# A change to a kernel

A Trainium2 kernel in raw Bass. Each change is traced through the code before it is run; then its result is given, and at the end why.

## The inputs

The reference program's inputs, by name, type and shape:

~~~text
x: float32 [1, 512, 1024]
ctx_2048: float32 [1, 8192, 1024]
mask_BxSxS2_ff0: float32 [1, 512, 8192]
L0_xattn_Wq: float32 [1024, 1024]
L0_xattn_bq: float32 [1024]
L0_xattn_Wk: float32 [1024, 1024]
L0_xattn_bk: float32 [1024]
L0_xattn_Wv: float32 [1024, 1024]
L0_xattn_bv: float32 [1024]
L0_attn_Wq: float32 [1024, 1024]
L0_attn_Wk: float32 [1024, 256]
L0_attn_Wv: float32 [1024, 256]
L0_attn_Wproj: float32 [1024, 1024]
L0_attn_q_gain: float32 [16]
L0_attn_q_A: float32 [1024, 16]
L0_attn_q_B: float32 [16, 1024]
L0_attn_k_A: float32 [1024, 16]
L0_attn_k_B: float32 [16, 256]
L0_attn_v_A: float32 [1024, 16]
L0_attn_v_B: float32 [16, 256]
L0_attn_p_A: float32 [1024, 16]
L0_attn_p_B: float32 [16, 1024]
L0_ffn_router_weight: float32 [16, 1024]
L0_ffn_e_bias: float32 [16]
L0_ffn_w_up: float32 [16, 1024, 512]
L0_ffn_w_down: float32 [16, 512, 1024]
L0_ffn_shared_up: float32 [1024, 2048]
L0_ffn_shared_down: float32 [2048, 1024]
~~~

## The kernel

This version passes the check below. Parts that the changes do not touch are left out, as marked.

~~~python
from contextlib import ExitStack
import numpy as np
import concourse.bass as bass
from concourse import mybir
F32 = mybir.dt.float32
F32R = mybir.dt.float32r
I32 = mybir.dt.int32
ALU = mybir.AluOpType
ACT = mybir.ActivationFunctionType
AX = mybir.AxisListType
P = 128
T = 512
D = 1024
TB = T // P
DB = D // P
W = 512
LN_EPS = 1e-5
def f32(ap):
    return ap.bitcast(F32)
# ... lines 20 to 25 left out
class Memory:
# ... lines 27 to 30 left out
    def psum(self, name, shape, dt=F32, stack=None):
        return (stack or self.stack).enter_context(self.nc.psum_tensor(name, shape, dt))
    def sem(self, name):
        return self.stack.enter_context(self.nc.semaphore(name))
def make_identity(pool, ident, done):
    pool.memset(ident[:, :], 0.0).then_inc(done, 1)
    pool.wait_ge(done, 1)
    pool.affine_select(out=ident[:, :], in_=ident[:, :], compare_op=ALU.not_equal, fill=1.0,
                       base=0, pattern=[[-1, P]], channel_multiplier=1).then_inc(done, 1)
class LayerNorm:
    def __init__(self, m):
        self.bn_done = m.sem("ln_bn_done")
        self.aggr_done = m.sem("ln_aggr_done")
        self.eps_done = m.sem("ln_eps_done")
        self.rstd_done = m.sem("ln_rstd_done")
        self.xn_done = m.sem("ln_xn_done")
    def stats(self, dve, turn, x, stats, mean_var, tb):
        n = TB * turn + tb
        for h in range(2):
            dve.bn_stats(stats[:, tb, h, :], x[:, tb, h * W:(h + 1) * W]).then_inc(self.bn_done, 1)
        dve.wait_ge(self.bn_done, 2 * n + 2)
        dve.bn_aggr(mean_var[:, tb, :], stats[:, tb, :, :]).then_inc(self.aggr_done, 1)
    def rstd(self, pool, turn, mean_var, rstd, consts, tb):
        n = TB * turn + tb
        pool.wait_ge(self.aggr_done, n + 1)
        pool.tensor_tensor(rstd[:, tb:tb + 1], mean_var[:, tb, 1:2], consts[:, 0:1],
                           ALU.add).then_inc(self.eps_done, 1)
        pool.wait_ge(self.eps_done, n + 1)
        pool.tensor_tensor(rstd[:, tb:tb + 1], rstd[:, tb:tb + 1], consts[:, 1:2],
                           ALU.pow).then_inc(self.rstd_done, 1)
    def norm(self, dve, turn, x, xn, mean_var, rstd, tb):
        dve.wait_ge(self.rstd_done, TB * turn + tb + 1)
        dve.tensor_scalar(xn[:, tb, :], x[:, tb, :], mean_var[:, tb, 0:1],
                          rstd[:, tb:tb + 1], ALU.subtract, ALU.mult).then_inc(self.xn_done, 1)
def cross_projections(nc, m, ins, resid, QT, K, V, raw, at, kv_loaded, ident, ln):
    QT_hi, QT_lo = QT
    K_hi, K_lo = K
    V_hi, V_lo = V
    SCALE = 1.0 / float(np.sqrt(D))
    GROUPS = 6
    HALVES = 2 * GROUPS
    x_loaded = [m.sem(f"a_x_loaded{t}") for t in range(TB)]
    bias_loaded = m.sem("a_bias_loaded")
    w_loaded = [m.sem(f"a_w_loaded{h}") for h in range(2)]
    ident_done = m.sem("a_ident_done")
    consts_done = m.sem("a_consts_done")
    xt_ready, xt_hi_done, xt_lo_done = m.sem("a_xt_ready"), m.sem("a_xt_hi"), m.sem("a_xt_lo")
    w_hi_done, w_split, w_used = m.sem("a_w_hi"), m.sem("a_w_split"), m.sem("a_w_used")
    out_ready, biased, out_hi, out_lo = (m.sem("a_out_ready"), m.sem("a_biased"),
                                         m.sem("a_out_hi"), m.sem("a_out_lo"))
    with ExitStack() as stage:
        sb = lambda *a: m.sb(*a, stack=stage)
        stats = sb("a_stats", [P, TB, 2, 6])
        mean_var = sb("a_mean_var", [P, TB, 2])
        rstd = sb("a_rstd", [P, TB])
        consts = sb("a_consts", [P, 2])
        b_cols = sb("a_b_cols", [P, 2 * DB])
        bv_rows = at("a_bv_rows", [P, D], F32, "s_sb")
        tmp = at("a_tmp", [P, 2, W], F32, "s_sb", 4096)
        bank = m.psum("a_banks", [P, 8, W], stack=stage)
        xT_hi = V_hi[:, 1, :, :].rearrange("p b n -> p (b n)").rearrange("p (e t) -> p e t", t=T)
        xT_lo = V_lo[:, 1, :, :].rearrange("p b n -> p (b n)").rearrange("p (e t) -> p e t", t=T)
        def w_buf(t, w):
            return t[:, 1, 4 * (w % 2):4 * (w % 2) + 4, :]
# ... lines 95 to 150 stand in the diff
                                lhs = [x[:, e, i * P:(i + 1) * P] for x in (xT_hi, xT_lo)]
                                rhs = [w_buf(x, w)[:, j, :] for x in (K_hi, K_lo)]
                            mm = matmul_3pass(bank[:, 4 * (g % 2) + i, :], *lhs, *rhs,
# ... lines 154 to 165 stand in the diff
                        else:
# ... lines 167 to 176 stand in the diff
                                   ACT.Copy).then_inc(xt_hi_done, 1)
                for g in range(GROUPS):
                    if 2 * g + 2 < HALVES:
                        weights_hi(2 * g + 2)
                    for o in range(4 * g, 4 * g + 4):
                        act.wait_ge(biased, o + 1)
                        act.activation(out_tile(o, True), tmp[:, o % 2, :], ACT.Copy).then_inc(out_hi, 1)
                    if 2 * g + 3 < HALVES:
                        weights_hi(2 * g + 3)
# ... lines 186 to 207 stand in the diff
                        weights_lo(2 * g + 2)
                    for o in range(4 * g, 4 * g + 4):
                        i = o % 4
                        dve.wait_ge(out_ready, o + 1)
                        if o >= 2:
# ... lines 213 to 225 stand in the diff
                                          ALU.subtract).then_inc(out_lo, 1)
                    if 2 * g + 3 < HALVES:
                        weights_lo(2 * g + 3)
H, HKV, HD = 16, 4, 64
GROUP = H // HKV
RANK = 16
RMS_EPS = float(np.finfo(np.float32).eps)
MASKED = -1e30
PAIRS = H // 2
UNITS = TB * PAIRS
PIECES = 3 * TB
CHUNKS = 16
STEPS = TB * CHUNKS
SPLITS = STEPS - TB
BODY = 2 * TB
Y_BANK, FILL_BANK = 4, 5
MINC = 2 * T // P
MAXC = (2 * T - 16) // P + 16
AB_SLOTS = (0, 1, 2, 3, 4, 5, 6, 8, 10, 11, 12, 13, 14, 15, 16, 17)
PIECE_SLOTS = {8: 7, 9: 18, 10: 20, 11: 28}
ROWS_SLOTS = {0: 24, 1: 40, 2: 56}
def attention(nc, m, ins, resid, QT, K, V, raw, s_sb, PT, at, kv_loaded, ident, y_dram, ln):
    QT_hi, QT_lo = QT
    K_hi, K_lo = K
    V_hi, V_lo = V
    PT_hi, PT_lo = PT
    names = """masked rowmax newmax stats_ready exp_done pt_ready pt_hi pt_lo pv_ready acc_done sum_done
        kv_hi kv_split recip zeros_done y_cleared scores_ready""".split()
    b = {n: m.sem("b_" + n) for n in names}
    mask_loaded = [m.sem(f"b_mask_loaded{i}") for i in range(4)]
    names = """tab_loaded consts_done causal_done ab_loaded p_loaded table_hi table_split
        xt_ready xt_hi xt_lo w_hi w_split group_done lr_ready lr_hi lr_lo
        out_ready piece_out ms_done rms_done gain_done gained normed cos_done sin_done
        rotated qk_ready qk_read v_step vss vnorm vn_done
        s_ready s_masked s_max s_exp pt_ready pt_act pt_dve y_ready recip_done y_done
        yv dot along y_out ab_ready ab_added add_done""".split()
    s = {n: m.sem("c_" + n) for n in names}
    with ExitStack() as stage:
        sb = lambda *a: m.sb(*a, stack=stage)
# ... lines 265 to 270 left out
        stats, mean_var = sb("c_stats", [P, TB, 2, 6]), sb("c_mean_var", [P, TB, 2])
        rstd, consts = sb("c_rstd", [P, TB]), sb("c_consts", [P, 3])
# ... lines 273 to 278 left out
        bank = m.psum("b_banks", [P, 8, W], stack=stage)
        S_ps, T_ps = bank[:, 0:2, :], bank[:, 2:4, :]
        zeros = at("c_zeros", [P, D], F32, "lr")
        lr_s, lr_lo = at("c_lr_s", [P, T], F32R, "lr"), at("c_lr_lo", [P, T], F32R, "lr", 2048)
        qT, y = at("c_qT", [P, PAIRS, T], F32, "QT_hi"), at("c_y", [P, TB, D], F32, "QT_lo")
        A_raw, A_hi, A_lo = (at("c_A_raw", [P, DB, P], F32, "QT_hi"), at("c_A_hi", [P, DB, P], F32R, "QT_hi", 4096),
                             at("c_A_lo", [P, DB, P], F32R, "QT_hi", 8192))
        B_raw = at("c_B_raw", [P, 3, W], F32, "QT_hi", 12288)
        B = at("c_B", [P, 3, 2, W], F32R, "QT_lo", 4096)
        B_m, B_s = B[:, :, 0, :], B[:, :, 1, :]
        p_s = at("c_p_s", [P, 2, D], F32R, "QT_lo", 4096)
        kT = at("c_kT", [P, HKV, T], F32, "V_hi1")
        lr_hi = at("c_lr_hi", [P, T], F32R, "V_hi1")
        v_sb, vn = at("c_v", [P, TB, HKV * HD], F32, "V_hi1", 8192), at("c_vn", [P, TB, HKV * HD], F32, "V_hi1", 12288)
        piece = at("c_piece", [P, 3, W], F32, "V_lo1")
        sq, cosp = at("c_sq", [P, 2, W], F32, "V_lo1", 6144), at("c_cosp", [P, 2, W], F32, "V_lo1", 10240)
        along = at("c_along", [P, 2, GROUP * HD], F32, "V_lo1", 14336)
        p_sb, pT_sb = at("c_probs", [P, 2, 2, W], F32, "s_sb"), at("c_PT", [P, 2, 2, W], F32, "PT")
        p_raw, p_hi = at("c_p_raw", [P, 2, D], F32, "s_sb"), at("c_p_hi", [P, 2, D], F32R, "PT")
        v_sq = at("c_v_sq", [P, TB * HKV * HD], F32, "PT")
        xT_hi, xT_lo = (x[:, 0, :, :].rearrange("p b n -> p (b n)").rearrange("p (e t) -> p e t", t=T)
                        for x in (V_hi, V_lo))
# ... lines 301 to 303 left out
        def split_tile(hi, u):
            par, q = (u // TB + 1) % 2, u % TB
            k, v = (K_hi, V_hi) if hi else (K_lo, V_lo)
# ... lines 307 to 309 left out
        def raw_tile(u):
            n = W if u % TB < 2 else D
            return raw[:, u % 2, :].rearrange("p (b n) -> p b n", n=n)
        def x_row(t):
            return raw[:, t // 2, (t % 2) * D:(t % 2 + 1) * D]
        def raw_loaded(eng, i, turn):
            eng.wait_ge(kv_loaded[i], 16 * (SPLITS // 2 + turn + 1))
        def w_piece(x, w):
            return x[:, (w // 2) % 2, 4 * (w % 2):4 * (w % 2) + 4, :]
        def w_raw(w):
            return raw[:, w % 2, :].rearrange("p (e n) -> p e n", n=W)
        def xt_tile(x, n):
            t, h = divmod(n % (2 * TB), 2)
# ... lines 323 to 341 left out
        def slot_read(eng, k):
            if k in AB_SLOTS:
                eng.wait_ge(s["ab_added"], AB_SLOTS.index(k) + 1)
                return True
            for j, at_slot in PIECE_SLOTS.items():
                if at_slot == k:
                    eng.wait_ge(s["qk_read"], j + 1)
                    return True
            for t, at_slot in ROWS_SLOTS.items():
                if at_slot == k:
                    eng.wait_ge(s["xt_lo"], 2 * TB + 2 * t + 1)
# ... lines 353 to 364 left out
        with nc.Block() as block:
            @block.sync
            def _(sp):
                def load(base, u):
                    sp.wait_ge(b["kv_split"], base + (u - 1))
                    sp.dma_start(raw[:, u % 2, :], ins["kv"][base + u]).then_inc(kv_loaded[u % 2], 16)
                with sp.Fori(1, SPLITS // 2) as it:
                    for u in range(2):
                        load(it * 2, u)
                def load_weights(w):
                    sp.dma_start(raw[:, w % 2, :], ins["attn_w"][w]).then_inc(kv_loaded[w % 2], 16)
                sp.wait_ge(b["kv_split"], SPLITS)
                load_weights(0)
                load_weights(1)
                for i in range(2):
                    sp.wait_ge(s["w_split"], i + 1)
                    sp.dma_start(raw[:, i, :].rearrange("p (t d) -> p t d", d=D),
                                 ins["x"][2 * i:2 * i + 2].rearrange("t p d -> p t d")).then_inc(kv_loaded[i], 16)
                sp.wait_ge(b["scores_ready"], STEPS)
                sp.dma_start(A_raw[:, :, :], ins["attn_A"]).then_inc(s["ab_loaded"], 16)
                sp.dma_start(B_raw[:, :, :], ins["attn_B"]).then_inc(s["ab_loaded"], 16)
                sp.wait_ge(s["xt_ready"], TB)
                load_weights(2)
                sp.wait_ge(s["xt_ready"], 2 * TB)
                load_weights(3)
                sp.dma_start(p_raw[0:3 * RANK, :, :], ins["attn_p"]).then_inc(s["p_loaded"], 16)
                for w in range(4, 10):
                    sp.wait_ge(s["w_split"], w - 1)
                    load_weights(w)
            @block.gpsimd
            def _(pool):
                for u in range(4):
                    pool.dma_start(s_sb[:, u, :], ins["mask"][u]).then_inc(mask_loaded[u], 16)
                pool.memset(zeros[:, :], 0.0).then_inc(b["zeros_done"], 1)
                pool.dma_start(cos[:, :, :], ins["cos"]).then_inc(s["tab_loaded"], 16)
                pool.dma_start(sin[:, :, :], ins["sin"]).then_inc(s["tab_loaded"], 16)
                pool.dma_start(gain[:, :], ins["gain"].to_broadcast([P, H])).then_inc(s["tab_loaded"], 16)
                pool.dma_start(stack_mask[:, :], ins["stack_mask"]).then_inc(s["tab_loaded"], 16)
                for i, c in enumerate((LN_EPS, -0.5, 0.5)):
                    pool.memset(consts[:, i:i + 1], c).then_inc(s["consts_done"], 1)
# ... lines 405 to 408 left out
                with pool.Fori(1, STEPS // 4) as it:
                    for u in range(4):
                        pool.wait_ge(b["pt_ready"], it * 4 + (u - 3))
                        pool.dma_start(s_sb[:, u, :], ins["mask"][it * 4 + u]).then_inc(mask_loaded[u], 16)
                pool.wait_ge(s["consts_done"], 3)
                for t in range(TB):
                    ln.rstd(pool, 1, mean_var, rstd, consts, t)
                pool.wait_ge(s["tab_loaded"], 64)
                def root(j):
# ... lines 418 to 422 left out
                    pool.tensor_tensor(ms[:, j % 3, 0:n], ms[:, j % 3, 0:n],
                                       consts[:, 1:2].to_broadcast([P, n]), ALU.pow).then_inc(s["rms_done"], 1)
                def turn_by_sin(j):
                    t, n = j % TB, heads(j)
                    pool.wait_ge(s["normed"], j + 1)
                    for k in range(2):
                        pool.tensor_tensor(half(sq, j, 2, k), half(piece, j, 3, 1 - k),
                                           sin[:, t, :].unsqueeze(1).to_broadcast([P, n, 32]),
                                           ALU.mult).then_inc(s["sin_done"], 1)
                def quarter(q):
                    t, g = divmod(q, HKV)
                    rows = along[:, q % 2, :].rearrange("p (a d) -> p a d", d=HD)
                    unit = vn[:, t, g * HD:(g + 1) * HD].unsqueeze(1).to_broadcast([P, GROUP, HD])
# ... lines 436 to 466 left out
            def _(pe):
# ... lines 468 to 479 left out
                def transpose(base, u, known):
                    pe.wait_ge(b["exp_done"], base + (u + 1))
                    if known >= 2:
                        pe.wait_ge(b["pt_lo"], base + (u - 1))
                    for k in range(4):
                        mm = pe.transpose(T_ps[:, u % 2, k * P:(k + 1) * P],
                                          s_sb[:, u % 4, k * P:(k + 1) * P], ident[:, :])
                    mm.then_inc(b["pt_ready"], 1)
# ... lines 488 to 509 left out
                def turn_x(t):
                    for h in range(2):
                        n = 2 * t + h
                        pe.wait_ge(ln.xn_done, TB + t + 1)
                        if n >= 2:
                            pe.wait_ge(s["xt_lo"], n - 1)
                        else:
                            pe.wait_ge(b["masked"], STEPS)
                        for i in range(4):
                            e = 4 * h + i
                            mm = pe.transpose(xt_bank(n)[:, i * P:(i + 1) * P], x_row(t)[:, e * P:(e + 1) * P],
                                              ident[:, :])
                        mm.then_inc(s["xt_ready"], 1)
# ... lines 523 to 529 left out
                def project(g, t, first, last, out):
                    rows = slice(t * P, (t + 1) * P)
                    for e in range(first, last):
                        pe.wait_ge(s["w_split"], 2 * g + e // 4 + 1)
# ... lines 534 to 537 left out
                def low_rank():
                    pe.wait_ge(s["table_split"], 1)
                    pe.wait_ge(s["xt_lo"], 2 * TB)
# ... lines 541 to 562 left out
                pe.wait_ge(s["xt_lo"], 2)
# ... lines 564 to 566 left out
                pe.wait_ge(s["xt_lo"], 4)
                project(0, 1, 0, DB, piece_bank(1))
                turn_x(3)
                pe.wait_ge(s["xt_lo"], 6)
# ... lines 571 to 651 left out
                def turn_y(t):
                    pe.wait_ge(s["y_out"], HKV * (t + 1))
                    for h in range(2):
# ... lines 655 to 663 left out
                        mm.then_inc(s["xt_ready"], 1)
# ... lines 665 to 694 left out
                def output(o, first, last):
                    t, c = divmod(o, 2)
                    if first == 0:
                        pe.wait_ge(s["xt_lo"], 2 * TB + 2 * t + 2)
# ... lines 699 to 720 left out
            def _(act):
# ... lines 722 to 725 left out
                def pt_hi(base, u, known):
# ... lines 727 to 729 left out
                    act.activation(PT_hi[:, u % 2, :], T_ps[:, u % 2, :], ACT.Copy).then_inc(b["pt_hi"], 1)
                def weights_hi(w):
                    raw_loaded(act, w % 2, w // 2 + (w >= 2))
                    if w < 4:
                        act.wait_ge(b["scores_ready"], STEPS if w >= 2 else SPLITS)
                    else:
                        act.wait_ge(s["group_done"], w // 2 - 1)
                    if w >= 6:
                        act.wait_ge(s["ab_added"], 4 * (w - 5))
                    act.activation(w_piece(K_hi, w), w_raw(w), ACT.Copy).then_inc(s["w_hi"], 1)
                def step(base, u, known):
# ... lines 741 to 749 left out
                    if known < SPLITS:
# ... lines 751 to 753 left out
                        act.activation(split_tile(True, u), raw_tile(u), ACT.Copy).then_inc(b["kv_hi"], 1)
# ... lines 755 to 757 left out
                def xt_hi(n):
                    act.wait_ge(s["xt_ready"], n + 1)
# ... lines 760 to 763 left out
                    act.activation(xt_tile(xT_hi, n), blocks(xt_bank(n)), ACT.Copy).then_inc(s["xt_hi"], 1)
# ... lines 765 to 782 left out
                def turned_piece(j):
# ... lines 784 to 787 left out
                    act.activation(dst, blocks(turn_bank(j)), ACT.Copy).then_inc(s["qk_read"], 1)
                def pt_act(u):
# ... lines 790 to 793 left out
                    act.activation(pT_sb[:, u % 2, 0, 0:n], bank[:, 0, 0:n], ACT.Copy).then_inc(s["pt_act"], 1)
# ... lines 795 to 811 left out
                act.activation(A_hi[:, :, :], A_raw[:, :, :], ACT.Copy).then_inc(s["table_hi"], 1)
                act.activation(B_m[:, :, :], B_raw[:, :, :], ACT.Copy).then_inc(s["table_hi"], 1)
# ... lines 814 to 818 left out
                act.activation(lr_hi[:, :], bank[:, 6, :], ACT.Copy).then_inc(s["lr_hi"], 1)
# ... lines 820 to 832 left out
                act.activation(p_hi[0:3 * RANK, :, :], p_raw[0:3 * RANK, :, :], ACT.Copy).then_inc(s["table_hi"], 1)
# ... lines 834 to 871 left out
            def _(dve):
                def pt_lo(base, u):
                    dve.wait_ge(b["pt_hi"], base + (u + 1))
                    dve.tensor_tensor(PT_lo[:, u % 2, :], T_ps[:, u % 2, :], f32(PT_hi[:, u % 2, :]),
                                      ALU.subtract).then_inc(b["pt_lo"], 1)
# ... lines 877 to 896 left out
                def weights_lo(w):
                    dve.wait_ge(s["w_hi"], w + 1)
                    dve.tensor_tensor(w_piece(K_lo, w), w_raw(w), f32(w_piece(K_hi, w)),
                                      ALU.subtract).then_inc(s["w_split"], 1)
# ... lines 901 to 910 left out
                def normalize(t):
                    dve.wait_ge(ln.rstd_done, TB + t + 1)
                    dve.tensor_scalar(x_row(t), resid[:, t, :], mean_var[:, t, 0:1], rstd[:, t:t + 1],
                                      ALU.subtract, ALU.mult).then_inc(ln.xn_done, 1)
                def step(base, u, known):
# ... lines 916 to 925 left out
                    else:
# ... lines 927 to 932 left out
                        dve.tensor_tensor(change[:, qb:qb + 1], now, before,
                                          ALU.subtract).then_inc(b["stats_ready"], 1)
# ... lines 935 to 937 left out
                    if known < SPLITS:
                        dve.wait_ge(b["kv_hi"], base + (u + 1))
                        dve.tensor_tensor(split_tile(False, u), raw_tile(u), f32(split_tile(True, u)),
                                          ALU.subtract).then_inc(b["kv_split"], 1)
# ... lines 942 to 957 left out
                def xt_lo(n):
                    dve.wait_ge(s["xt_hi"], n + 1)
                    dve.tensor_tensor(xt_tile(xT_lo, n), blocks(xt_bank(n)), f32(xt_tile(xT_hi, n)),
                                      ALU.subtract).then_inc(s["xt_lo"], 1)
# ... lines 962 to 1038 left out
                def take_along(q):
# ... lines 1040 to 1042 left out
                    dve.tensor_tensor(y[:, t, cols], y[:, t, cols], along[:, q % 2, :],
                                      ALU.subtract).then_inc(s["y_out"], 1)
# ... lines 1045 to 1065 left out
                dve.tensor_tensor(A_lo[:, :, :], A_raw[:, :, :], f32(A_hi[:, :, :]),
                                  ALU.subtract).then_inc(s["table_split"], 1)
# ... lines 1068 to 1082 left out
                dve.tensor_tensor(lr_lo[:, :], bank[:, 6, :], f32(lr_hi[:, :]), ALU.subtract).then_inc(s["lr_lo"], 1)
# ... lines 1084 to 1177 left out
def ffn(nc, m, ins, resid, ident, xn_dram, y_dram, ln, out):
# ... lines 1179 to 1184 left out
    s = {n: m.sem("d_" + n) for n in names}
    rows_loaded = [m.sem(f"d_rows{t}") for t in range(TB)]
    with ExitStack() as stage:
# ... lines 1188 to 1202 left out
        stats, mean_var = sb("d_stats", [P, TB, 2, 6]), sb("d_mean_var", [P, TB, 2])
        rstd, consts = sb("d_rstd", [P, TB]), sb("d_consts", [P, 2])
# ... lines 1205 to 1227 left out
        bank = m.psum("d_banks", [P, 8, W], stack=stage)
        H_BANK, A_BANK, X_BANK, Y_BANK = 2, 3, 4, 6
        lgt = bank[:, 7, :].rearrange("p (t n) -> p t n", n=P)
        before = bank[:, 6, 0:TB * E].rearrange("p (t e) -> p t e", e=E)
# ... lines 1232 to 1246 left out
        def shared_piece_free(eng, i, before_last=None):
            if 8 <= i < 12:
                eng.wait_ge(s["logits_ready"], 1)
            elif 12 <= i < 16:
                eng.wait_ge(s["unit_ready"], i - 11)
            elif 16 <= i < 20:
                eng.wait_ge(s["unit_ready"], 24)
            elif 20 <= i < 24:
                eng.wait_ge(s["unit_ready"], 24 + i - 19)
            elif 24 <= i < 28:
                eng.wait_ge(s["unit_ready"], 36)
            elif i >= 28:
                eng.wait_ge(s["e_used"], before_last * 8 + 12)
        def shared_split(eng, i):
            if 4 <= i < 8:
                eng.wait_ge(s["s_split_pool"], i - 3)
            else:
                eng.wait_ge(s["s_split"], i + 1 if i < 4 else i - 3)
        def unit_bank(n):
            return bank[:, n % 4 if n < 12 else n % 2, :]
        def unit_bank_free(eng, n):
            if n >= 4:
                b = n - 4 if n < 14 else n - 2
                if is_up(b):
                    eng.wait_ge(s["unit_relu"], ups_before(b + 1))
                else:
                    eng.wait_ge(s["unit_added"], downs_before(b + 1))
        def last_chunk(eng):
            eng.wait_ge(s["meta_done"], 1)
# ... lines 1276 to 1278 left out
        with nc.Block() as block:
            @block.sync
            def _(sp):
                def load_shared(i):
                    if i >= 2:
                        shared_split(sp, i - 2)
                    sp.dma_start(s_raw[:, i % 2, :], ins["shared_w"][i]).then_inc(s[f"s_loaded{i % 2}"], 16)
                def load_expert(k, j, what, e):
                    if not isinstance(k, int) or k >= EXPERT_RAW:
                        sp.wait_ge(s["e_split"], k - EXPERT_RAW + 1)
                        sp.sem_inc(s["sp_waited"], 1)
                    src = ins["w_up"][e][:, 2 * j:2 * j + 2, :] if what == "up" else ins["w_down"][e][:, j, :]
                    dst = wide(e_raw[:, j, :]) if what == "up" else e_raw[:, j, :]
                    sp.dma_start(dst, src).then_inc(s[f"e_loaded{j}"], 16)
# ... lines 1293 to 1304 left out
                sp.wait_ge(ln.xn_done, 3 * TB)
                sp.dma_start(xn_dram.rearrange("(t p) d -> p t d", p=P), xn[:, :, :]).then_inc(s["xn_stored"], 16)
# ... lines 1307 to 1309 left out
                sp.wait_ge(s["xn_stored"], 16)
                sp.wait_ge(s["xt_ready"], 2 * TB)
# ... lines 1312 to 1349 left out
            def _(pool):
# ... lines 1351 to 1356 left out
                pool.memset(consts[:, 0:1], LN_EPS).then_inc(s["consts_done"], 1)
                pool.memset(consts[:, 1:2], -0.5).then_inc(s["consts_done"], 1)
# ... lines 1359 to 1386 left out
                def shared_lo(i):
                    hi, lo = shared_place(i)
                    pool.wait_ge(s["s_hi"], i + 1)
                    pool.tensor_tensor(lo, s_raw[:, i % 2, :], f32(hi), ALU.subtract).then_inc(s["s_split_pool"], 1)
# ... lines 1391 to 1431 left out
            def _(pe):
# ... lines 1433 to 1498 left out
                for n in range(2 * TB):
                    t, h = divmod(n, 2)
                    pe.wait_ge(ln.xn_done, 2 * TB + t + 1)
                    if n >= 2:
                        pe.wait_ge(s["xt_lo_done"], n - 1)
# ... lines 1504 to 1506 left out
                    mm.then_inc(s["xt_ready"], 1)
                pe.wait_ge(s["xt_lo_done"], 2 * TB)
# ... lines 1509 to 1595 left out
            def _(act):
                def shared_hi(i, before_last=None):
                    act.wait_ge(s[f"s_loaded{i % 2}"], 16 * (i // 2 + 1))
                    shared_piece_free(act, i, before_last)
                    act.activation(shared_place(i)[0], s_raw[:, i % 2, :], ACT.Copy).then_inc(s["s_hi"], 1)
# ... lines 1601 to 1612 left out
                def expert_hi(k, turn, j, first):
# ... lines 1614 to 1618 left out
                    act.activation(e_hi[:, first + j, :], e_raw[:, j, :], ACT.Copy).then_inc(s["e_hi"], 1)
                def rows_hi(c):
                    for h in range(2):
                        act.wait_ge(s["tx_ready"], c * 2 + h + 1)
                        act.activation(xgT_hi[:, 4 * h:4 * h + 4, :], blocks(bank[:, X_BANK + h, :]),
                                       ACT.Copy).then_inc(s["tx_hi"], 1)
# ... lines 1625 to 1629 left out
                def a_hi(c):
                    act.wait_ge(s["ta_ready"], c + 1)
                    act.activation(eaT_hi[:, :, :], blocks(bank[:, A_BANK, :]), ACT.Copy).then_inc(s["ta_hi"], 1)
                def y(c, k_end):
# ... lines 1634 to 1636 left out
                    act.activation(wide(y_sb[:, :]), bank[:, Y_BANK:Y_BANK + 2, :], ACT.Copy).then_inc(s["y_done"], 1)
# ... lines 1638 to 1643 left out
                act.activation(rw_pair[:, :, 0:E], rw, ACT.Copy).then_inc(s["rw_hi_done"], 1)
                for n in range(2 * TB):
                    act.wait_ge(s["xt_ready"], n + 1)
                    act.activation(xt_tile(xT_hi, n), xt_bank(n), ACT.Copy).then_inc(s["xt_hi_done"], 1)
                shared_hi(2)
                act.wait_ge(s["logits_ready"], 1)
                act.activation(lT, bank[:, 6, :], ACT.Copy).then_inc(s["lg_read"], 1)
# ... lines 1651 to 1653 left out
                act.activation(lg_lo[:, :, :], lgt[:, :, 2 * E:3 * E], ACT.Copy).then_inc(s["lg_read"], 1)
# ... lines 1655 to 1738 left out
                for t in range(TB - 1):
                    act.wait_ge(s["add_done"], t + 1)
                    act.dma_start(out[t], resid[:, t, :]).then_inc(s["out_stored"], 16)
                for c in range(2):
                    act.wait_ge(s["unit_added"], 31 + c)
                    act.wait_ge(s["add_done"], TB)
                    act.dma_start(out[TB - 1][:, c * W:(c + 1) * W],
                                  resid[:, TB - 1, c * W:(c + 1) * W]).then_inc(s["out_stored"], 16)
                act.wait_ge(s["out_stored"], 16 * (TB + 1))
            @block.vector
            def _(dve):
# ... lines 1750 to 1754 left out
                def shared_lo(i):
                    hi, lo = shared_place(i)
                    dve.wait_ge(s["s_hi"], i + 1)
                    dve.tensor_tensor(lo, s_raw[:, i % 2, :], f32(hi), ALU.subtract).then_inc(s["s_split"], 1)
                def unit_lo(n):
# ... lines 1760 to 1762 left out
                    dve.tensor_tensor(aT_lo[:, i, :], a_u[:, :], f32(aT_hi[:, i, :]),
                                      ALU.subtract).then_inc(s["unit_lo"], 1)
# ... lines 1765 to 1771 left out
                def expert_lo(k, j, first):
                    dve.wait_ge(s["e_hi"], k + 1)
                    dve.tensor_tensor(e_lo[:, first + j, :], e_raw[:, j, :], f32(e_hi[:, first + j, :]),
                                      ALU.subtract).then_inc(s["e_split"], 1)
                def rows_lo(c):
                    for h in range(2):
                        dve.wait_ge(s["tx_hi"], c * 2 + h + 1)
                        part = slice(4 * h, 4 * h + 4)
                        dve.tensor_tensor(xgT_lo[:, part, :], blocks(bank[:, X_BANK + h, :]),
                                          f32(xgT_hi[:, part, :]), ALU.subtract).then_inc(s["tx_lo"], 1)
                def a_lo(c):
                    dve.wait_ge(s["ta_hi"], c + 1)
                    dve.tensor_tensor(eaT_lo[:, :, :], blocks(bank[:, A_BANK, :]), f32(eaT_hi[:, :, :]),
                                      ALU.subtract).then_inc(s["ta_lo"], 1)
# ... lines 1786 to 1852 left out
                def route_slots():
                    for k in range(TOPK):
                        step(dve.tensor_tensor(key, before, pick[k], ALU.mult))
                        step(dve.tensor_reduce(pos[:, k, :], key, AX.X, ALU.add))
                        step(dve.tensor_tensor(key, pick[k], first_slot[:, :].unsqueeze(1).to_broadcast(eshape),
# ... lines 1858 to 1862 left out
                    for n in range(1, T // P):
# ... lines 1864 to 1866 left out
                def route_lanes():
                    for i in range(TOPK * TB):
                        k, t = divmod(i, TB)
# ... lines 1870 to 1876 left out
                for t in range(TB):
                    ln.stats(dve, 2, resid, stats, mean_var, t)
                    if t >= 1:
                        ln.norm(dve, 2, resid, xn, mean_var, rstd, t - 1)
                ln.norm(dve, 2, resid, xn, mean_var, rstd, TB - 1)
                dve.wait_ge(s["rw_hi_done"], 1)
                dve.tensor_tensor(rw_pair[:, :, 2 * E:3 * E], rw, f32(rw_pair[:, :, 0:E]),
                                  ALU.subtract).then_inc(s["rw_split"], 1)
                for n in range(2 * TB):
                    dve.wait_ge(s["xt_hi_done"], n + 1)
                    dve.tensor_tensor(xt_tile(xT_lo, n), xt_bank(n), f32(xt_tile(xT_hi, n)),
                                      ALU.subtract).then_inc(s["xt_lo_done"], 1)
# ... lines 1889 to 1989 left out
                def add_rows(t):
                    dve.wait_ge(rows_loaded[t], 16 * TOPK)
                    for k in range(TOPK):
# ... lines 1993 to 1997 left out
                        op = dve.scalar_tensor_tensor(resid[:, t, :], rows[i], weights[:, k, t:t + 1],
                                                      resid[:, t, :], ALU.mult, ALU.add)
# ... lines 2000 to 2012 left out
def build(nc, ins, out):
    xn_dram = nc.dram_tensor("xn_dram", (T, D), F32, kind="Internal").ap()
    y_dram = nc.dram_tensor("y_dram", (MAXC * P, D), F32, kind="Internal").ap()
    with ExitStack() as stack:
        m = Memory(nc, stack)
        resid = m.sb("resid", [P, TB, D])
        ident = m.sb("ident", [P, P])
        ln = LayerNorm(m)
        with ExitStack() as stage:
            sizes = {"QT_hi": 16384, "QT_lo": 16384, "K_hi": 32768, "K_lo": 32768, "V_hi": 32768, "V_lo": 32768,
                     "raw": 16384, "s_sb": 8192, "PT": 8192, "lr": 4096}
# ... lines 2024 to 2026 left out
                starts[n], end = end, end + size
            starts["V_hi1"], starts["V_lo1"] = starts["V_hi"] + 16384, starts["V_lo"] + 16384
            def at(name, shape, dt, region, extra=0):
                return nc.alloc_sbuf_tensor_at(name, shape, dt, offset=starts[region] + extra)
            QT = [at(n, [P, DB, T], F32R, n) for n in ("QT_hi", "QT_lo")]
            K = [at(n, [P, 2, DB, W], F32R, n) for n in ("K_hi", "K_lo")]
            V = [at(n, [P, 2, 4, D], F32R, n) for n in ("V_hi", "V_lo")]
            raw = at("raw", [P, 2, 2048], F32, "raw")
            s_sb = at("b_scores", [P, 4, W], F32, "s_sb")
            PT = [at(n, [P, 2, W], F32R, "PT", i * 4096) for i, n in enumerate(("b_PT_hi", "b_PT_lo"))]
            kv_loaded = [m.sem(f"kv_loaded{i}") for i in range(2)]
            cross_projections(nc, m, ins, resid, QT, K, V, raw, at, kv_loaded, ident, ln)
            attention(nc, m, ins, resid, QT, K, V, raw, s_sb, PT, at, kv_loaded, ident, y_dram, ln)
        ffn(nc, m, ins, resid, ident, xn_dram, y_dram, ln, out)
def lay_out(a):
    f = np.float32
    c = np.ascontiguousarray
    col = lambda v: v.reshape(DB, P).T
    pieces = lambda w, cols: w.reshape(-1, 4, P, cols, W).transpose(3, 0, 2, 1, 4).reshape(-1, P, 4 * W)
    x, ctx = a["x"][0], a["ctx_2048"][0]
    past = ctx[:ctx.shape[0] - T]
    k = past.reshape(-1, T, 2, 4, P).transpose(0, 2, 4, 3, 1).reshape(-1, 2, P, 4 * W)
    v = past.reshape(-1, 2, 2, P, D).transpose(0, 1, 3, 2, 4).reshape(-1, 2, P, 2 * D)
    mask = a["mask_BxSxS2_ff0"][0].reshape(TB, P, -1, W).transpose(2, 0, 1, 3)
    att = lambda n: a["L0_attn_" + n]
    ffn = lambda n: a["L0_ffn_" + n]
    A, B, low_p = np.zeros((D, P), f), np.zeros((P, 3 * W), f), np.zeros((3 * RANK, 2, D), f)
    for i in range(3):
        A[:, 32 * i:32 * i + 16], A[:, 32 * i + 16:32 * i + 32] = att("k_A"), att("v_A")
        B[32 * i:32 * i + 16, 0:256], B[32 * i + 16:32 * i + 32, 256:512] = att("k_B"), att("v_B")
        low_p[16 * i:16 * i + 16, 0], low_p[16 * i:16 * i + 16, 1] = att("p_A").T, att("p_B")
    A[:, 96:112], A[:, 112:128] = att("q_A"), att("q_A")
    B[96:112, 512:], B[112:128, 512:] = att("q_B"), att("q_B")
    low = np.zeros((P, 5), f)
    low[64:96, 0] = low[32:64, 1] = low[112:128, 1] = low[16:32, 2] = low[32:48, 3] = -1.0
    low[96:112, 4] = 1.0
    up = ffn("shared_up").reshape(DB, P, 4, 4, P).transpose(2, 3, 1, 0, 4).reshape(4, 4, P, D)
    down = ffn("shared_down").reshape(4, 4, P, D)
    inv_freq = f(1.0) / f(10000.0) ** (np.arange(0, HD, 2, dtype=f) / f(HD))
    angle = (np.arange(T, dtype=f)[:, None] * inv_freq[None, :]).astype(np.float64)
# ... lines 2067 to 2073 stand in the diff
        "mask": c(np.concatenate([mask[-1:], mask[:-1]]).reshape(-1, P, W)),
        "attn_w": c(pieces(np.concatenate([att("Wk"), att("Wv"), att("Wq"), att("Wproj")], 1), 5)),
        "attn_A": c(A.reshape(DB, P, P).transpose(1, 0, 2)),
        "attn_B": c(B.reshape(P, 3, W)),
        "attn_p": low_p,
        "stack_mask": low,
        "cos": table(np.cos(angle)),
        "sin": table(np.sin(angle)),
        "gain": c(att("q_gain").reshape(1, H)),
        "shared_w": c(np.concatenate([up, down], 1).reshape(-1, P, D)),
        "router_w": c(ffn("router_weight").T.reshape(DB, P, E).transpose(1, 0, 2)),
        "e_bias": c(ffn("e_bias").reshape(1, E)),
        "iota": np.arange(P, dtype=f).reshape(1, P),
        "rank": np.arange(E, 0, -1, dtype=f).reshape(1, E),
        "tok_id": c(np.arange(T, dtype=f).reshape(TB, P).T),
        "w_up": c(ffn("w_up").reshape(E, DB, P, MI).transpose(0, 2, 1, 3)),
        "w_down": c(ffn("w_down").reshape(E, MI // P, P, D).transpose(0, 2, 1, 3)),
    }
def kernel(**inputs):
    import concourse.bacc as bacc
    from concourse.bass_utils import run_bass_kernel_spmd
    arrays = lay_out({n: np.asarray(v) for n, v in inputs.items()})
    nc = bacc.Bacc("TRN2", target_bir_lowering=False, num_devices=1, dynamic_dma_scratch_size=8192)
    ins = {n: nc.dram_tensor(n, v.shape, mybir.dt.from_np(v.dtype), kind="ExternalInput").ap()
           for n, v in arrays.items()}
    out = nc.dram_tensor("out", (TB, P, D), F32, kind="ExternalOutput").ap()
    build(nc, ins, out)
    result = run_bass_kernel_spmd(nc, [arrays], core_ids=[0]).results[0]["out"]
    return result.reshape(1, T, D)
~~~

## The check

Each version is built for the chip and then run in the instruction-level simulator with its race detector on. The run must end, and the outputs must be finite and agree with the reference within bounds. A version can fail by a data race, a semaphore race, a deadlock, NaN or inf, wrong values, a read of memory that it has not written, or a refusal by the build. The simulator fills memory that was never written with NaN and refuses most reads of bytes that still belong to an earlier tile.

## Change 1, to the kernel above

~~~diff
--- before.py
+++ after.py
@@ -95,56 +95,88 @@
         def out_tile(o, hi):
             g, i = divmod(o, 4)
             if g < 2:
-                return (QT_hi if hi else QT_lo)[:, 4 * g + i, :]
+                return (V_hi if hi else V_lo)[:, 0, i, g * W:(g + 1) * W]
             if g < 4:
-                return (K_hi if hi else K_lo)[:, 0, 4 * (g - 2) + i, :]
-            return (V_hi if hi else V_lo)[:, 0, i, (g - 4) * W:(g - 3) * W]
+                return (QT_hi if hi else QT_lo)[:, 4 * (g - 2) + i, :]
+            return (K_hi if hi else K_lo)[:, 0, 4 * (g - 4) + i, :]
+        def w_loaded_upto(eng, w):
+            eng.wait_ge(w_loaded[w % 2], 16 * (w // 2 + 1 + (w % 2 == 0)))
+        def w_feature(x, w, j):
+            return x[:, w % 2, j * W:(j + 1) * W]
         with nc.Block() as block:
             @block.sync
             def _(sp):
-                for t in range(TB):
+                def load_x(t):
                     sp.dma_start(resid[:, t, :], ins["x"][t]).then_inc(x_loaded[t], 16)
-                for w in range(HALVES):
+                def load_half(h):
+                    sp.dma_start(raw[:, 0, h * D:(h + 1) * D],
+                                 ins["xattn_w"][0][:, h * D:(h + 1) * D]).then_inc(w_loaded[0], 16)
+                load_x(0)
+                load_x(1)
+                load_half(0)
+                load_x(2)
+                load_half(1)
+                load_x(3)
+                for w in range(1, HALVES):
                     if w >= 2:
-                        sp.wait_ge(w_split, w - 1)
+                        sp.wait_ge(w_split, 4 + w - 2 if w > 2 else 4)
                     sp.dma_start(raw[:, w % 2, :], ins["xattn_w"][w]).then_inc(w_loaded[w % 2], 16)
                 for n in range(2):
-                    sp.wait_ge(w_split, HALVES - 1 + n)
+                    sp.wait_ge(w_split, HALVES + 2 + n)
                     sp.dma_start(raw[:, n, :], ins["kv"][n]).then_inc(kv_loaded[n], 16)
             @block.gpsimd
             def _(pool):
-                pool.dma_start(b_cols[:, :], ins["xattn_b_cols"]).then_inc(bias_loaded, 16)
-                pool.dma_start(bv_rows[:, :], ins["xattn_bv"].to_broadcast([P, D])).then_inc(bias_loaded, 16)
                 pool.memset(consts[:, 0:1], LN_EPS).then_inc(consts_done, 1)
                 pool.memset(consts[:, 1:2], -0.5).then_inc(consts_done, 1)
                 make_identity(pool, ident, ident_done)
                 pool.wait_ge(consts_done, 2)
-                for t in range(TB):
-                    ln.rstd(pool, 0, mean_var, rstd, consts, t)
+                def first_weights_lo(j):
+                    pool.wait_ge(w_hi_done, j + 1)
+                    pool.tensor_tensor(w_buf(K_lo, 0)[:, j, :], w_feature(raw, 0, j), f32(w_buf(K_hi, 0)[:, j, :]),
+                                       ALU.subtract).then_inc(w_split, 1)
+                ln.rstd(pool, 0, mean_var, rstd, consts, 0)
+                ln.rstd(pool, 0, mean_var, rstd, consts, 1)
+                first_weights_lo(0)
+                first_weights_lo(1)
+                ln.rstd(pool, 0, mean_var, rstd, consts, 2)
+                first_weights_lo(2)
+                first_weights_lo(3)
+                ln.rstd(pool, 0, mean_var, rstd, consts, 3)
+                pool.dma_start(b_cols[:, :], ins["xattn_b_cols"]).then_inc(bias_loaded, 16)
+                pool.dma_start(bv_rows[:, :], ins["xattn_bv"].to_broadcast([P, D])).then_inc(bias_loaded, 16)
             @block.tensor
             def _(pe):
                 pe.wait_ge(ident_done, 2)
-                for n in range(2 * TB):
-                    t, h = divmod(n, 2)
+                def turn_x(t):
                     pe.wait_ge(ln.xn_done, t + 1)
-                    if n >= 2:
-                        pe.wait_ge(xt_lo_done, n - 1)
-                    for i in range(4):
-                        e = 4 * h + i
-                        mm = pe.transpose(bank[:, 6 + n % 2, i * P:(i + 1) * P],
-                                          resid[:, t, e * P:(e + 1) * P], ident[:, :])
-                    mm.then_inc(xt_ready, 1)
-                pe.wait_ge(xt_lo_done, 2 * TB)
+                    for h in range(2):
+                        n = 2 * t + h
+                        if n >= 2:
+                            pe.wait_ge(xt_lo_done, n - 1)
+                        for i in range(4):
+                            e = 4 * h + i
+                            mm = pe.transpose(bank[:, 6 + n % 2, i * P:(i + 1) * P],
+                                              resid[:, t, e * P:(e + 1) * P], ident[:, :])
+                        mm.then_inc(xt_ready, 1)
+                turn_x(0)
+                turn_x(1)
                 for w in range(HALVES):
                     g, h = divmod(w, 2)
-                    pe.wait_ge(w_split, w + 1)
+                    if w:
+                        pe.wait_ge(w_split, w + 4)
                     for i in range(4):
                         o = 4 * g + i
                         if h == 0 and g >= 2:
                             pe.wait_ge(biased, o - 7)
+                        if g == 1 and h == 0 and i >= 2:
+                            pe.wait_ge(xt_lo_done, 2 * TB)
+                        if g == 0:
+                            pe.wait_ge(xt_lo_done, 2 * i + h + 1)
                         for j in range(4):
                             e = 4 * h + j
-                            if g < 4:
+                            if w == 0:
+                                pe.wait_ge(w_split, j + 1)
+                            if g >= 2:
                                 lhs = [w_buf(x, w)[:, j, i * P:(i + 1) * P] for x in (K_hi, K_lo)]
                                 rhs = [xT_hi[:, e, :], xT_lo[:, e, :]]
                             else:
@@ -154,12 +186,14 @@
                                               first=e == 0, last=e == DB - 1)(pe)
                         if h == 1:
                             mm.then_inc(out_ready, 1)
+                        if w == 0 and i < 2:
+                            turn_x(i + 2)
                     if h == 0:
                         mm.then_inc(w_used, 1)
             @block.scalar
             def _(act):
                 def weights_hi(w):
-                    act.wait_ge(w_loaded[w % 2], 16 * (w // 2 + 1))
+                    w_loaded_upto(act, w)
                     if w >= 2:
                         if w % 2 == 0:
                             act.wait_ge(w_used, w // 2)
@@ -167,10 +201,19 @@
                             act.wait_ge(out_ready, 4 * (w // 2))
                     act.activation(w_buf(K_hi, w), raw[:, w % 2, :].rearrange("p (e n) -> p e n", n=W),
                                    ACT.Copy).then_inc(w_hi_done, 1)
-                weights_hi(0)
-                weights_hi(1)
+                def first_weights_hi(j):
+                    act.wait_ge(w_loaded[0], 16 * (j // 2 + 1))
+                    act.activation(w_buf(K_hi, 0)[:, j, :], w_feature(raw, 0, j), ACT.Copy).then_inc(w_hi_done, 1)
+                first_weights_hi(0)
+                first_weights_hi(1)
                 for n in range(2 * TB):
                     t, h = divmod(n, 2)
+                    if n == 2:
+                        first_weights_hi(2)
+                    if n == 3:
+                        first_weights_hi(3)
+                    if n == 6:
+                        weights_hi(1)
                     act.wait_ge(xt_ready, n + 1)
                     act.activation(xT_hi[:, 4 * h:4 * h + 4, t * P:(t + 1) * P],
                                    bank[:, 6 + n % 2, :].rearrange("p (e t) -> p e t", t=P),
@@ -186,22 +229,35 @@
             @block.vector
             def _(dve):
                 def weights_lo(w):
-                    dve.wait_ge(w_hi_done, w + 1)
+                    dve.wait_ge(w_hi_done, w + 4)
                     dve.tensor_tensor(w_buf(K_lo, w), raw[:, w % 2, :].rearrange("p (e n) -> p e n", n=W),
                                       f32(w_buf(K_hi, w)), ALU.subtract).then_inc(w_split, 1)
-                for t in range(TB):
+                def x_stats(t):
                     dve.wait_ge(x_loaded[t], 16)
                     ln.stats(dve, 0, resid, stats, mean_var, t)
-                for t in range(TB):
-                    ln.norm(dve, 0, resid, resid, mean_var, rstd, t)
-                for n in range(2 * TB):
+                def xt_lo(n):
                     t, h = divmod(n, 2)
                     dve.wait_ge(xt_hi_done, n + 1)
                     dst = (slice(None), slice(4 * h, 4 * h + 4), slice(t * P, (t + 1) * P))
                     dve.tensor_tensor(xT_lo[dst], bank[:, 6 + n % 2, :].rearrange("p (e t) -> p e t", t=P),
                                       f32(xT_hi[dst]), ALU.subtract).then_inc(xt_lo_done, 1)
-                weights_lo(0)
+                x_stats(0)
+                x_stats(1)
+                ln.norm(dve, 0, resid, resid, mean_var, rstd, 0)
+                ln.norm(dve, 0, resid, resid, mean_var, rstd, 1)
+                xt_lo(0)
+                xt_lo(1)
+                x_stats(2)
+                xt_lo(2)
+                ln.norm(dve, 0, resid, resid, mean_var, rstd, 2)
+                xt_lo(3)
+                x_stats(3)
+                xt_lo(4)
+                ln.norm(dve, 0, resid, resid, mean_var, rstd, 3)
+                xt_lo(5)
                 weights_lo(1)
+                xt_lo(6)
+                xt_lo(7)
                 dve.wait_ge(bias_loaded, 32)
                 for g in range(GROUPS):
                     if 2 * g + 2 < HALVES:
@@ -213,13 +269,12 @@
                             dve.wait_ge(out_lo, o - 1)
                         psum = bank[:, 4 * (g % 2) + i, :]
                         if g < 2:
-                            op = dve.tensor_scalar(tmp[:, o % 2, :], psum, b_cols[:, o:o + 1], SCALE,
+                            op = dve.tensor_tensor(tmp[:, o % 2, :], psum, bv_rows[:, g * W:(g + 1) * W], ALU.add)
+                        elif g < 4:
+                            op = dve.tensor_scalar(tmp[:, o % 2, :], psum, b_cols[:, o - 8:o - 7], SCALE,
                                                    ALU.add, ALU.mult)
-                        elif g < 4:
-                            op = dve.tensor_scalar(tmp[:, o % 2, :], psum, b_cols[:, o:o + 1], None, ALU.add)
                         else:
-                            op = dve.tensor_tensor(tmp[:, o % 2, :], psum, bv_rows[:, (g - 4) * W:(g - 3) * W],
-                                                   ALU.add)
+                            op = dve.tensor_scalar(tmp[:, o % 2, :], psum, b_cols[:, o - 8:o - 7], None, ALU.add)
                         op.then_inc(biased, 1)
                         dve.wait_ge(out_hi, o + 1)
                         dve.tensor_tensor(out_tile(o, False), tmp[:, o % 2, :], f32(out_tile(o, True)),
@@ -2067,7 +2122,7 @@
     table = lambda t: c(t.astype(f).reshape(TB, P, HD // 2).transpose(1, 0, 2))
     return {
         "x": c(x.reshape(TB, P, D)),
-        "xattn_w": c(np.concatenate([pieces(a["L0_xattn_W" + n].T, 2) for n in "qkv"])),
+        "xattn_w": c(np.concatenate([pieces(a["L0_xattn_W" + n].T, 2) for n in "vqk"])),
         "xattn_b_cols": c(np.concatenate([col(a["L0_xattn_bq"]), col(a["L0_xattn_bk"])], 1)),
         "xattn_bv": c(a["L0_xattn_bv"].reshape(1, D)),
         "kv": c(np.concatenate([k, v], 1).reshape(-1, P, 2048)),
~~~

### Trace

1. The hunks, in the diff's order.
   - `out_tile`: groups 0-1 go to V[:,0], 2-3 to QT, 4-5 to K[:,0].
   - New helpers: `w_loaded_upto` and `w_feature`.
   - sync: x loads interleaved with two half loads of weight 0 into `raw[:,0]`, both counting on `w_loaded[0]`; shifted `w_split` waits.
   - gpsimd: bias DMAs moved last; `first_weights_lo(j)` counts on `w_split`.
   - tensor: `turn_x` split up and woven into w=0; new `xt_lo_done` and `w_split` waits; operand roles swapped at g=2.
   - scalar: `first_weights_hi(j)`; `weights_hi(1)` placed at n=6.
   - vector: reordered stats, norm and `xt_lo`; bias branch reordered.
   - `lay_out`: weight order "vqk".

2. `out_tile` memory. V[:,0,i,g*W:(g+1)*W] lies in half 0 of V, while xT is `V_hi[:, 1, ...]`, half 1. K[:,0] receives groups 4-5, while `w_buf` is `t[:, 1, ...]`. The halves are disjoint, so outputs touch neither xT nor live weights.

3. Feature indices. With "vqk", w=0..3 is V, 4..7 Q, 8..11 K. For g<2, xT is lhs and the weight is rhs, giving token rows, and bias is `bv_rows[:, g*W:(g+1)*W]`. For g=2, o=8 gives `b_cols[:, 0:1]` with SCALE; for g=4, o=16 gives column 8, where bk starts. The last, o=23, gives column 15 of 16. Values agree.

4. SP waits after the halves. w=1 has none and uses fresh `raw[:,1]`. w=2 waits `w_split` 4, all features of weight 0 split. w=3 waits 4+3-2=5, after weight 1. w=11 waits 13, weight 9. The kv loads wait 14 and 15, and the total is 4+11=15. Each reload of `raw` thus follows its last reader, and the subtract follows ACT's copy through `w_hi_done`.

5. `w_loaded_upto`. w=1: 16. w=2: 16*(1+1+1)=48, two halves plus w=2. w=10: 16*7=112 = 32+5*16. Those full counts are consistent. The partial count used by `first_weights_hi` is taken separately in step 9.

6. Can `w_split`, now counted by Pool and DVE, be reached by the wrong increments? PE at w=0, i=0 waits `w_split` j+1 up to 4 before `turn_x(2)`. ACT reaches `weights_hi(1)` only after `xt_ready` 6, which needs `turn_x(2)`. DVE's `weights_lo(1)` waits `w_hi_done` 5. So Pool's four increments precede DVE's first through PE, `xt_ready`, ACT and `w_hi_done`. That chain closes it.

7. Is there a cycle among the queues?
   - DVE: stats 0,1; Pool rstd 0,1; norm 0,1; PE n=0,1; ACT; `xt_lo` 0,1. PE n=2 needs `xt_lo_done` 1 and n=3 needs 2.
   - Pool, after `first_weights_lo(0)` and (1), needs `aggr_done` 3; DVE's `x_stats(2)` follows `xt_lo(1)`. ACT does feature 2 before waiting `xt_ready` 3, and feature 3 before `xt_ready` 4, both available from `turn_x(1)`.
   - PE w=0, i=0 gets `w_split` 4. `turn_x(2)` needs xn 3 and `xt_lo_done` 3 then 4; DVE issues norm(2) and `xt_lo(3)` before `x_stats(3)`.
   - i=1 needs 3; `turn_x(3)` needs xn 4 and `xt_lo_done` 5 then 6. DVE has `xt_lo(4)`, norm(3), `xt_lo(5)` in that order.
   - ACT's `weights_hi(1)` needs only `w_loaded[1]` 16; then DVE's `weights_lo(1)` runs, then `xt_lo` 6,7. i=3 of w=0 needs 7, and i=3 of w=1 needs 8.
   - Later, weight 2 needs `w_used` 1, which comes from the final matmul of w=0; the inner `mm` in `turn_x` is local. w=3 needs `out_ready` 4 from w=1. No cycle appears.

8. PSUM and operands. Group 0 uses banks 0-3 while transposes use 6-7. Group 1, i>=2, reaches banks 6-7 only after `xt_lo_done` 8. xT for tile i, half h is item n=2i+h, and the wait is 2*i+h+1. Pool reads `raw` and `K_hi` and writes `K_lo`, all SBUF, so its PSUM prohibition is not touched. In-place norm follows `rstd_done`, which follows `aggr_done` and `bn_done`. The bias DMAs share a semaphore but are awaited at 32, their sum.

9. The half loads. SP issues `load_half(0)`, `load_x(2)`, `load_half(1)` with no wait between. Both halves execute `.then_inc(w_loaded[0], 16)`. ACT executes `act.wait_ge(w_loaded[0], 16 * (j // 2 + 1))`: threshold 16 for j=0,1 and 32 for j=2,3. Is 16 reachable only by half 0?
   Each DMA posts its 16 as separate engine completions. The Trainium skill's DMA page says that two DMAs in flight on one semaphore let the lower threshold pass before the earlier one has landed, and that completion is not FIFO per issuing engine. For instance, 12 increments of half 0 and 4 of half 1 make 16 while four engines' rows of `raw[:, 0, 0:1024]` are still arriving.
   Could `load_x(2)` between them serialise them? It counts on `x_loaded[2]` and SP waits for nothing, so no. Does ACT's wait precede the issue of half 1? SP has no dependence on ACT here, so no. Nothing orders half 1's increments after the wait for 16.

10. Contrast within the code: x tiles have one semaphore per tile, and all later weight loads into a parity are spaced by `w_split`, so one load per semaphore is in flight. `bias_loaded` and `tab_loaded` are awaited at their full sums. The 16 threshold with 32 pending is the new exception. The data consequence is ACT's copy of `w_feature(raw, 0, 0)`, and Pool's subtract after it, possibly reading bytes not landed.

11. Weighing. Queue order, banks, indices and bias mapping hold, and no deadlock was found. The remaining fault is the wait for 16 on `w_loaded[0]`, which increments of two unordered DMAs can meet. It exists on every schedule since SP never waits between them. The forecast is a semaphore race, with the unordered read of `raw` as its secondary form.

Verdict before the run: it fails with a semaphore race (chance of passing: 6 in 100).

### Result

The version failed with a semaphore race.

~~~text
SemaphoreRace: Activation (I-808) waits for semaphore $112 a_w_loaded0 >= 16, which can be met by SP (I-66) (incremented it to 16) and also by SP (I-68) (incremented it to 32): on hardware the wait may pass after either.
~~~

## Trying a fix

Step 9 found this fault: Activation (I-808) waits for `a_w_loaded0` at 16, which SP (I-66), half 0, and SP (I-68), half 1, can both meet. The repair tried here puts half 1's increments after half 0's full 16. An SP wait between the two loads does so without another semaphore.

~~~diff
--- before.py
+++ after.py
@@ -116,4 +116,5 @@
                 load_half(0)
                 load_x(2)
+                sp.wait_ge(w_loaded[0], 16)
                 load_half(1)
                 load_x(3)
~~~

SP now issues half 1 only after half 0's increments have arrived, so the increment to 32 is ordered after those that the wait for 16 counts. No total changes: 32 still means both halves, and weight 2 still makes 48 after `w_split` reaches 4. SP's new wait depends only on its own earlier DMA, so it adds no cycle. The remaining risk is a fault hidden behind the first, such as the mixed counts on `w_split` or the moved bias loads. Chance of passing: 90 in 100.

The patched version passed the check.

The run confirms that `sp.wait_ge(w_loaded[0], 16)` removes the race, and the check found no second fault behind it; the patched version was not run on a chip. It cures the fault, with more order than a separate semaphore for one half would need. It gives up the overlap of the two halves: half 1, `load_x(3)` and weight 1 are all issued only after half 0 has landed, while `load_x(2)` may still overlap it.

## Why change 1 failed

The rule is in the message and in the Trainium skill's DMA page: two DMAs in flight on one semaphore can fill a lower threshold before the earlier one has landed. A chip can be harmed: ACT's copy into `w_buf(K_hi, 0)` may read stale bytes of `raw` (not run).

The passing kernel loaded weight 0 with one DMA and issued the next load of that parity only after `sp.wait_ge(w_split, w - 1)`.

The trace in hindsight. The forecast was right, and step 9 decided it; step 9 holds. The recounts hold too: 48 for w=2, 112 for w=10, 13 for the load of w=11, a `w_split` total of 15. Step 6 closes Pool against DVE on `w_split` through PE, `xt_ready`, ACT and `w_hi_done`, and the patched version passed with that order unchanged. The failing run did not test step 7's claim of no cycle; the patched version, which only adds a wait on SP, ran to its end.

To carry over. When one DMA is split into parts that are awaited separately, check that a later part's increments on the same semaphore are ordered after the wait for the lower threshold, or after the increments which that wait counts. If they are ordered after neither, that threshold does not prove that the first part has landed.
